# A change to a kernel

A Trainium2 kernel in raw Bass. Each change is traced through the code before it is run; then its result is given, and at the end why.

## The inputs

From the reference program:

~~~python
kernel_name = 'mk_metaformer_d1_conv_nchw128_570e5f'
~~~

The reference program's inputs, by name, type and shape:

~~~text
x: float32 [32, 128, 110, 110]
L0_conv_conv_w: float32 [1, 128, 7, 7]
L0_conv_conv_b: float32 [1]
L0_conv_bn_g: float32 [1]
L0_conv_bn_b: float32 [1]
L0_conv_bn_m: float32 [1]
L0_conv_bn_v: float32 [1]
L0_conv_w_qkv: float32 [384, 128]
L0_conv_b_qkv: float32 [384]
L0_conv_w_o: float32 [128, 128]
L0_conv_b_o: float32 [128]
L0_conv_ln1_g: float32 [128]
L0_conv_ln1_b: float32 [128]
L0_conv_w1: float32 [256, 128]
L0_conv_b1: float32 [256]
L0_conv_w2: float32 [128, 256]
L0_conv_b2: float32 [128]
L0_conv_ln2_g: float32 [128]
L0_conv_ln2_b: float32 [128]
L0_ffn_gate_w: float32 [64, 128]
L0_ffn_gate_b: float32 [64]
L0_ffn_weight1: float32 [64, 129, 512]
L0_ffn_weight2: float32 [64, 513, 128]
~~~

## The kernel

This version passes the check below. Parts that the changes do not touch are left out, as marked.

~~~python
import numpy as np
import concourse.bass as bass
from concourse import mybir
from contextlib import ExitStack
F32 = mybir.dt.float32
BF16 = mybir.dt.bfloat16
U32 = mybir.dt.uint32
ALU = mybir.AluOpType
ACT = mybir.ActivationFunctionType
AX = mybir.AxisListType
C = 128
H = 110
NPIX = H * H
# ... lines 14 to 16 left out
KTOK = 768
NCH = KTOK // 128
HALF = KTOK // 2
# ... lines 20 to 22 left out
E = 64
TOPE = 8
HID = 512
MAPS = NTAP + E
ROWS = NPIX + KTOK
# ... lines 28 to 34 left out
BR = 22
AR = 11
NA = H // AR
YD = 3
LG = 28
DVE_PER, ACT_PER = 800, 20
C_ID, C_ONE, C_LT, C_SH = 0, 128, 256, 384
# ... lines 42 to 47 left out
NCONST = C_RAMP + 7
# ... lines 49 to 72 left out
        self.eng, self.it, self.products = eng, it, {}
    def times(self, per):
        if per not in self.products:
# ... lines 76 to 78 left out
class Own:
    def __init__(self, eng, sem, k, per, before=0):
        self.eng, self.sem, self.per, self.before, self.n = eng, sem, per, before, 0
        self.times = k.times if isinstance(k, Round) else lambda per: k * per
    def step(self, ins):
        ins.then_inc(self.sem, 1)
        self.n += 1
    def wait(self):
        self.eng.wait_ge(self.sem, self.times(self.per) + (self.before + self.n))
    def link(self, ins):
        self.step(ins)
        self.wait()
    def pad(self):
        assert self.n < self.per, self.n
        self.eng.sem_inc(self.sem, self.per - self.n)
# ... lines 94 to 104 left out
def hold(eng, sem):
    eng.sem_inc(sem, 1)
def token_phase(nc, B, io, scr, outer):
    ctx = ExitStack()
    with ctx:
        def sb(name, shape, dt=F32):
            return ctx.enter_context(nc.sbuf_tensor(name, shape, dt))
        sem = outer["sem"]
        K = outer["K"]
        lists = outer["lists"]
# ... lines 115 to 117 left out
        table = scr["table"]
        logits = scr["logits"]
# ... lines 120 to 152 left out
        pix, stok, qtok, sd, rs, bh = [sb(n, [128, 6]) for n in ("pix", "stok", "qtok", "sd", "rs", "bh")]
        pixi = sb("pixi", [128, 6], U32)
        mv = sb("mv", [128, 6, 2])
        bs = sb("bs", [128, 6, 6])
# ... lines 157 to 165 left out
        OE = [sb(f"OE{i}", [128, HALF]) for i in range(2)]
# ... lines 167 to 176 left out
        XG, XP = [pmem[:, 768 * i:768 * (i + 1)].rearrange("p (c n) -> p c n", c=NCH) for i in (0, 1)]
# ... lines 178 to 201 left out
        S = {n: sem(n) for n in names}
        def at(k, per, n):
            return k[0].times(per) + (k[1] * per + n)
# ... lines 205 to 223 left out
        EQ_AT, SEL_AT = 38, 44
        YACT_AT = range(10, 34)
        block = ctx.enter_context(nc.Block())
# ... lines 227 to 241 left out
            def load(k, t):
                n = LAST_GROUP[t - 2] if t >= 2 else LAST_GROUP[t + NX - 2] - GROUPS
                sp.wait_ge(S["rows_ready"], at(k, GROUPS, GROUPS + n))
                m, row = CHUNK_ROWS[t], sum(CHUNK_ROWS[:t])
                sp.dma_start(XR[t % 2][:, 0:m * H],
                             io["x"][bass.ds(number(k), 1), :, row * H:(row + m) * H].rearrange("a c n -> (a c) n")
                             ).then_inc(x_in[t % 2], 16)
            def one(kd, ka, nxt):
                if kd is not None:
                    for t in range(2, NX):
                        load(kd, t)
                    for b in range(5):
                        if b < YD:
                            sp.wait_ge(S["y_rows"], at(kd, YD, b + 1))
                        else:
                            sp.wait_ge(S["y_rows_act"], at(kd, 5 - YD, b - YD + 1))
                        sp.dma_start(table[bass.ds(kd[0].times(ROWS) + b * BR * H, BR * H), :].rearrange("(h w) c -> w h c", w=H),
                                     XT[:, b * BR:(b + 1) * BR, :]).then_inc(S["y_stored"], 16)
                        sp.dma_start(scr["current"][b * BR * H:(b + 1) * BR * H, :].rearrange("(h w) c -> w h c", w=H),
                                     XT[:, b * BR:(b + 1) * BR, :]).then_inc(S["y_stored"], 16)
                if nxt is not None:
                    load(nxt, 0)
                    load(nxt, 1)
                if ka is not None:
                    sp.wait_ge(S["x1_ready"], at(ka, 1, 1))
                    sp.dma_start(table[bass.ds(ka[0].times(ROWS) + (NPIX - ROWS), KTOK), :].rearrange("(t p) c -> p t c", p=128),
                                 X1[:, :, :]).then_inc(S["tok_stored"], 16)
                    sp.wait_ge(S["sel_lg_ready"], at(ka, 1, 1))
                    sp.dma_start(logits[bass.ds(number(ka), 1), :, NPIX:ROWS].rearrange("a e n -> (a e) n"), LS
                                 ).then_inc(S["sel_lg_stored"], 16)
# ... lines 272 to 286 left out
        def _(pool):
            def one(it, kd, ka):
# ... lines 289 to 307 left out
                if kd is not None:
# ... lines 309 to 315 left out
                    for b in range(5):
                        rows = slice(b * BR, (b + 1) * BR)
# ... lines 318 to 336 left out
        def _(act):
            a_ = nc.scalar
# ... lines 339 to 341 left out
            def one(it, kd, ka):
                own = Own(act, act_own, it, ACT_PER)
# ... lines 344 to 350 left out
                def turned(ps, n):
# ... lines 352 to 356 left out
                def gate_logits(first, last):
                    for q in range(first, last):
# ... lines 359 to 366 left out
                        if q % 2:
                            rows = 8 if b < 13 else 6
# ... lines 369 to 381 left out
                if ka is not None:
                    turned(PS[0], 1)
                    act.wait_ge(S["qkv_ps"], at(ka, 3, 1))
                    a_.activation(F[0].rearrange("p (a n) -> p a n", a=2), halves(PS[1]), ACT.Identity, bias=bna[:, 3:4],
                                  scale=0.25).then_inc(S["qk_copied"], 1)
# ... lines 387 to 395 left out
                for n in range(48):
                    if kd is not None and n == GELU_AT:
                        act.wait_ge(S["conv_ready"], at(kd, 1, 1))
                        own.link(a_.activation(t0[:, :], PO[0][0:H, 0:H], ACT.Gelu, bias=bna[0:H, 2:3], scale=bna[0:H, 1:2]))
                        a_.activation(imp[:, :], t0[:, :], ACT.Exp, scale=-1.0).then_inc(S["gelu_exp_ready"], 1)
                    if kd is not None and n == SD2_AT:
                        act.wait_ge(S["var2_ready"], at(kd, 1, 1))
                        a_.activation(t0[:, :], gsc[:, :], ACT.Sqrt, bias=eps[0:H, 1:2]).then_inc(S["sd2_ready"], 1)
                    if kd is not None and n in YACT_AT:
                        first = YD * BR + (n - YACT_AT[0]) * (H - YD * BR) // len(YACT_AT)
                        last = YD * BR + (n + 1 - YACT_AT[0]) * (H - YD * BR) // len(YACT_AT)
# ... lines 407 to 412 left out
                    a_.activation(PR[n % 4][:, :, :], halves(PS[n % 2]), ACT.Exp).then_inc(S["exp_done"], 1)
# ... lines 414 to 433 left out
                if ka is not None:
# ... lines 435 to 437 left out
                    a_.activation(LS.rearrange("p (a n) -> p a n", a=2), halves(PS[0])[0:E], ACT.Identity,
                                  bias=bcol[0:E, 4:5]).then_inc(S["sel_lg_ready"], 1)
                own.pad()
            def heads_out(act, ka, g):
# ... lines 442 to 444 left out
                a_.activation(OE[g % 2][:, :], PD[g % 2][:, 0:HALF], ACT.Copy).then_inc(S["o_copied"], 1)
# ... lines 446 to 449 left out
        def _(dve):
# ... lines 451 to 460 left out
            dve.sem_inc(pool_ready, 1)
# ... lines 462 to 472 left out
            dve.sem_inc(S["setup_done"], 1)
            def one(it, kd, ka):
                own = Own(dve, dve_own, it, DVE_PER, before=DVE_PER)
# ... lines 476 to 481 left out
                def stats(src):
                    for c in range(NCH):
                        step(v.bn_stats(bs[:, c, :], src[:, c, :]))
                    own.wait()
# ... lines 486 to 492 left out
                def tokens():
# ... lines 494 to 496 left out
                    dve.wait_ge(S["tokens_in"], at(ka, 192, 192))
# ... lines 498 to 501 left out
                    own.wait()
# ... lines 503 to 510 left out
                    dve.sem_inc(S["qk_split"], 1)
# ... lines 512 to 526 left out
                def variance():
                    own.wait()
# ... lines 529 to 535 left out
                    v.tensor_tensor(var[:, :], var[:, :], t0[:, :], ALU.add).then_inc(S["var_ready"], 1)
                def scale_maps():
                    dve.wait_ge(S["sd_ready"], at(kd, 1, 1))
# ... lines 539 to 560 left out
                def search(i):
# ... lines 562 to 568 left out
                    v.tensor_reduce(cnt[:, 0:m], cmpb[:, 0:m, :], AX.X, ALU.add).then_inc(S["cnt_ready"], 1)
# ... lines 570 to 574 left out
                def masks():
                    step(v.tensor_scalar(eqx[:, 0:H], imp[:, :], thr[:, 0:1], None, ALU.is_equal))
                    link(v.tensor_scalar(gt[:, :], imp[:, :], thr[:, 0:1], None, ALU.is_gt))
                    v.tensor_reduce(eqx[:, H:H + 1], gt[:, :], AX.X, ALU.add).then_inc(S["eq_ready"], 1)
# ... lines 579 to 587 left out
                def list_operands():
# ... lines 589 to 607 left out
                    own.wait()
                    dve.sem_inc(S["ranks_ready"], 1)
# ... lines 610 to 616 left out
                def read_list():
# ... lines 618 to 625 left out
                    v.tensor_copy(lists[:, bass.ds(kd[0].times(6), 6)], pix[:, :]).then_inc(S["rows_known"], 1)
                def norm_stats(n):
                    stats(U)
                    dve.sem_inc(S["u_var"], 1)
                def norm(gi, n):
# ... lines 631 to 634 left out
                    own.wait()
# ... lines 636 to 650 left out
                for n in range(48):
                    if A:
                        dve.wait_ge(S["max_ps"], at(ka, 48, n + 1))
                        v.tensor_reduce(mx[:, n:n + 1], halves(PS[n % 2]), AX.XY, ALU.max).then_inc(S["max_read"], 1)
# ... lines 655 to 660 left out
                if A:
# ... lines 662 to 666 left out
                    v.tensor_tensor(m3[:, 2, :], mr[:, :], m3[:, 1, :], ALU.subtract).then_inc(S["max_split"], 1)
# ... lines 668 to 703 left out
                if A:
# ... lines 705 to 710 left out
                    dve.sem_inc(S["tokens_ready"], 1)
# ... lines 712 to 715 left out
        def _(pe):
            t = nc.tensor
            pe.sem_inc(S["rows_ready"], GROUPS)
            pe.wait_ge(wloaded, NLOADS * 16)
            t.matmul(PO[0][:, 0:MAPS], K[:, C_ONE:C_ONE + 128], WG[:, :], start=True, stop=True).then_inc(wsummed, 1)
            pe.wait_ge(S["setup_done"], 1)
            def one(it, kd, ka):
# ... lines 723 to 787 left out
                def weigh(m):
                    g, kc = m // 6, m % 6
                    pe.wait_ge(S["exp_done"], at(ka, 48, 2 * m + 2))
# ... lines 791 to 844 left out
                for n in range(48):
# ... lines 846 to 855 left out
                    if n >= 2:
                        pe.wait_ge(S["exp_done"], at(ka, 48, n - 1))
# ... lines 858 to 884 left out
                if A:
                    pe.wait_ge(S["h_ready"], at(ka, 2, 2))
                    for c in range(NCH):
# ... lines 888 to 900 left out
                    project(PS[0], WG[:, NTAP:MAPS], S["sel_lg_ps"])
                if D:
                    pe.wait_ge(S["rows_known"], at(kd, 1, 1))
                if A:
                    pe.wait_ge(S["sel_lg_ready"], at(ka, 1, 1))
            rounds(pe, one)
def pick_phase(nc, B, io, scr, outer):
    ctx = ExitStack()
# ... lines 909 to 976 stand in the diff
            once = Own(dve, own_sem, 0, PER)
# ... lines 978 to 1028 stand in the diff
        def sb(name, shape, dt=F32):
            return ctx.enter_context(nc.sbuf_tensor(name, shape, dt))
        sem = outer["sem"]
        K, PT = outer["K"], outer["PT"]
        PTv = PT[:, :].rearrange("d (b e) -> d e b", e=E)
        W1S = [sb(f"W1S{i}", [C, 4, HID]) for i in range(2)]
        W1B = [sb(f"W1B{i}", [1, 4, HID]) for i in range(2)]
        W2S = [sb(f"W2S{i}", [128, 4, 4, C]) for i in range(2)]
        W2B = [sb(f"W2B{i}", [1, 4, C]) for i in range(2)]
# ... lines 1038 to 1041 left out
        psH = [outer["psum"][i] for i in range(2)]
        psT = [outer["psum"][2 + i] for i in range(2)]
        psO = [outer["psum2"][i][:, 0, :] for i in range(2)]
        w_in = [sem(f"w_in{i}") for i in range(2)]
        S = {n: sem("ex_" + n) for n in "zeroed picked h_ps h_ready hT_ps hT_ready o_ps o_ready stored0 stored1".split()}
        at = lambda k, per, n: k * per + n
        block = ctx.enter_context(nc.Block())
        NG = E // 4
        @block.sync
        def _(sp):
            sp.sem_inc(S["o_ps"], 2)
            with sp.Fori(0, NG // 2) as i:
                for u in range(2):
                    sp.wait_ge(S["o_ps"], at(i, 2, u + 1))
                    e = i * 8 + 4 * u
                    sp.dma_start(W1S[u][:, :, :], io["weight1"][bass.ds(e, 4), 0:C, :].rearrange("e d n -> d e n")
                                 ).then_inc(w_in[u], 16)
                    sp.dma_start(W1B[u][:, :, :], io["weight1"][bass.ds(e, 4), C:C + 1, :].rearrange("e d n -> d e n")
                                 ).then_inc(w_in[u], 16)
                    for c in range(4):
                        sp.dma_start(W2S[u][:, :, c, :], io["weight2"][bass.ds(e, 4), c * 128:(c + 1) * 128, :].rearrange(
                            "e p n -> p e n")).then_inc(w_in[u], 16)
                    sp.dma_start(W2B[u][:, :, :], io["weight2"][bass.ds(e, 4), HID:HID + 1, :].rearrange("e d n -> d e n")
                                 ).then_inc(w_in[u], 16)
        @block.gpsimd
        def _(pool):
            with pool.Fori(0, NG // 2) as i:
                for u in range(2):
                    pool.wait_ge(S["o_ready"], at(i, 2, u + 1))
                    hold(pool, outer["pool_held"])
                    for j in range(4):
                        pool.dma_start(scr["expert_out"][:, bass.ds(i * 8 + 4 * u + j, 1), :].rearrange("b a c -> b (a c)"),
                                       OS[u][32 * j:32 * j + B, :]).then_inc(S[f"stored{u}"], 16)
            for u in range(2):
                pool.wait_ge(S[f"stored{u}"], NG // 2 * 64)
        @block.vector
        def _(dve):
            v = nc.vector
            for u in range(2):
                v.memset(PTE[u][:, :, :], 0.0).then_inc(S["zeroed"], 1)
            dve.wait_ge(S["zeroed"], 2)
            with dve.Fori(0, NG // 2) as i:
                for u in range(2):
                    dve.wait_ge(S["o_ps"], at(i, 2, u + 1))
                    v.tensor_copy(PTE[u][:, :, 0:B], PTv[:, bass.ds(i * 8 + 4 * u, 4), :]).then_inc(S["picked"], 1)
                for u in range(2):
                    dve.wait_ge(S["hT_ps"], at(i, 2, u + 1))
                    v.tensor_copy(HST[u][:, :, :], psT[u][:, :].rearrange("p (c n) -> p c n", c=4)).then_inc(S["hT_ready"], 1)
                    dve.wait_ge(S["o_ps"], at(i, 2, u + 3))
                    v.tensor_copy(OS[u][:, :], psO[u][:, 0:C]).then_inc(S["o_ready"], 1)
                for u in range(2):
                    dve.wait_ge(S[f"stored{u}"], at(i, 64, 64))
        @block.scalar
        def _(act):
            with act.Fori(0, NG // 2) as i:
                for u in range(2):
                    act.wait_ge(S["h_ps"], at(i, 2, u + 1))
                    nc.scalar.activation(HS[u][:, :], psH[u][:, :], ACT.Gelu).then_inc(S["h_ready"], 1)
        @block.tensor
        def _(pe):
            t = nc.tensor
            ones = K[0:1, C_ONE:C_ONE + 32]
            with pe.Fori(0, NG // 2) as i:
                for u in range(2):
                    pe.wait_ge(w_in[u], at(i, 7 * 16, 7 * 16))
                    pe.wait_ge(S["picked"], at(i, 2, u + 1))
# ... lines 1108 to 1112 left out
                for u in range(2):
                    pe.wait_ge(S["h_ready"], at(i, 2, u + 1))
                    for c in range(4):
                        ins = t.transpose(psT[u][:, c * 128:(c + 1) * 128], HS[u][:, c * 128:(c + 1) * 128],
                                          K[:, C_ID:C_ID + 128])
                    ins.then_inc(S["hT_ps"], 1)
                    pe.wait_ge(S["hT_ready"], at(i, 2, u + 1))
                    for c in range(4):
                        for j in range(4):
                            t.matmul(psO[u][32 * j:32 * j + 32, 0:C], HST[u][:, c, 32 * j:32 * j + 32], W2S[u][:, j, c, :],
                                     start=(c == 0), stop=False)
                    for j in range(4):
# ... lines 1125 to 1131 stand in the diff
            return ctx.enter_context(nc.sbuf_tensor(name, shape, dt))
        sem = outer["sem"]
        K, topv, rows, lists = outer["K"], outer["topv"], outer["rows"], outer["lists"]
        table = scr["table"]
        OE = sb("sOE", [128, C])
        XG = sb("sXG", [128, TOPE, C])
        WK = sb("WK", [128, TOPE, C])
        DG = sb("DG", [128, TOPE, 128])
        IR = sb("IR", [128, TOPE, 128])
        EQ = sb("EQ", [128, TOPE, TOPE, 128])
        EL = sb("EL", [128, TOPE, 128])
        rk, tv, dup = sb("rk", [128, TOPE]), sb("tv", [128, TOPE]), sb("dup", [128, TOPE])
        ri = sb("sri", [128, TOPE], U32)
        T6 = [sb(f"T6{s}", [128, NCH, C]) for s in range(2)]
# ... lines 1146 to 1179 stand in the diff
                    pool.indirect_dma_start(table[:, :], bass.IndirectOffsetOnAxis(ap=li[:, n:n + 1], axis=0),
# ... lines 1181 to 1319 stand in the diff
            "sem": lambda name: ctx.enter_context(nc.semaphore(name)),
            "K": ctx.enter_context(nc.sbuf_tensor("K", [128, NCONST], F32)),
            "lists": ctx.enter_context(nc.sbuf_tensor("lists", [128, B * NCH], U32)),
            "topv": ctx.enter_context(nc.sbuf_tensor("topv", [128, B // 2 * TOPE], F32)),
            "rows": ctx.enter_context(nc.sbuf_tensor("rows", [128, B // 2 * TOPE], F32)),
# ... lines 1325 to 1331 stand in the diff
        nc.disable_value_cache = False
# ... lines 1333 to 1340 stand in the diff
    def g(name):
        return np.asarray(inputs[name])
    x = g("x")
    B = x.shape[0]
    b_qkv, b1 = g("L0_conv_b_qkv"), g("L0_conv_b1")
    arrays = {
        "x": x.reshape(B, C, NPIX), "conv_w": g("L0_conv_conv_w").reshape(C, NTAP), "gateT": g("L0_ffn_gate_w").T,
        "wqkvT": g("L0_conv_w_qkv").T, "woT": g("L0_conv_w_o").T, "w1T": g("L0_conv_w1").T, "w2T": g("L0_conv_w2").T,
        "bq": b_qkv[:C], "bk": b_qkv[C:2 * C], "bv": b_qkv[2 * C:], "b_o": g("L0_conv_b_o"),
# ... lines 1350 to 1357 left out
    io = {n: nc.dram_tensor("in_" + n, a.shape, F32, kind="ExternalInput").ap() for n, a in arrays.items()}
    io["out"] = nc.dram_tensor("out", (B, C, NPIX), F32, kind="ExternalOutput").ap()
    scr = {
        "parts": nc.dram_tensor("parts", (2, C, 3, KTOK), BF16, kind="Internal").ap(),
        "current": nc.dram_tensor("current", (NPIX, C), F32, kind="Internal").ap(),
        "table": nc.dram_tensor("table", (B * ROWS, C), F32, kind="Internal").ap(),
        "logits": nc.dram_tensor("logits", (B, E, ROWS), F32, kind="Internal").ap(),
        "picked": nc.dram_tensor("picked", (B // 2 * 128, TOPE * C), F32, kind="Internal").ap(),
        "expert_out": nc.dram_tensor("expert_out", (B, E, C), F32, kind="Internal").ap(),
    }
    build(nc, B, io, scr)
    r = _run(nc, [{"in_" + n: a for n, a in arrays.items()}], core_ids=[0])
    return r.results[0]["out"].reshape(B, C, H, H)
~~~

## The check

Each version is built for the chip and then run in the instruction-level simulator with its race detector on. The run must end, and the outputs must be finite and agree with the reference within bounds. A version can fail by a data race, a semaphore race, a deadlock, NaN or inf, wrong values, a read of memory that it has not written, or a refusal by the build. The simulator fills memory that was never written with NaN and refuses most reads of bytes that still belong to an earlier tile.

## Change 1, to the kernel above

~~~diff
--- before.py
+++ after.py
@@ -909,68 +909,99 @@
     with ctx:
         def sb(name, shape, dt=F32):
             return ctx.enter_context(nc.sbuf_tensor(name, shape, dt))
+        def two(name, shape, dt=F32):
+            return [sb(f"{name}{u}", shape, dt) for u in range(2)]
         sem = outer["sem"]
         K, topv, rows, PT = outer["K"], outer["topv"], outer["rows"], outer["PT"]
-        L = [sb(f"L{u}", [128, ROWS]) for u in range(2)]
+        L = two("L", [128, ROWS])
         ex = sb("ex", [128, ROWS], BF16)
-        mval, pv8, pbase, eps5 = sb("mval", [128, TOPE]), sb("pv8", [128, TOPE]), sb("pbase", [128, 1]), sb("eps5", [128, 1])
-        nmax, z, rz = sb("nmax", [128, 1]), sb("z", [128, 1]), sb("rz", [128, 1])
+        mval, pv8, XG = two("mval", [128, TOPE]), two("pv8", [128, TOPE]), two("XG", [128, TOPE, C])
+        nmax, z, ri = two("nmax", [128, 1]), two("z", [128, 1]), two("ri", [128, TOPE], U32)
+        pbase, eps5, rz = sb("pbase", [128, 1]), sb("eps5", [128, 1]), sb("rz", [128, 1])
         mi = sb("mi", [128, TOPE], U32)
-        ri = sb("ri", [128, TOPE], U32)
         rf = sb("rf", [128, TOPE])
-        XG = sb("XG", [128, TOPE, C])
         XN = sb("XN", [128, TOPE, C])
         bs = sb("pbs", [128, TOPE, 6])
         bh = sb("pbh", [128, TOPE])
         mv = sb("pmv", [128, TOPE, 2])
-        sd, rs = sb("psd", [128, TOPE]), sb("prs", [128, TOPE])
-        pooled = sb("pooled", [128, C])
-        ps = outer["psum"][0]
+        sd, rs, shift = sb("psd", [128, TOPE]), sb("prs", [128, TOPE]), sb("pshift", [128, TOPE])
+        ps = [outer["psum"][u] for u in range(2)]
         own_sem = sem("pick_own")
-        S = {n: sem("pick_" + n) for n in """l_in max_ready exp_done idx_ready rows_in kept var_ready sd_ready
-            pooled_ready turned pair_done""".split()}
+        l_in = [sem(f"pick_l_in{u}") for u in range(2)]
+        S = {n: sem("pick_" + n) for n in """max_ready exp_done idx_ready rows_in kept var_ready sd_ready
+            scale_ready scaled summed""".split()}
         at = lambda k, per, n: k * per + n
         PER = 60
+        PAIRS = B // 2
         block = ctx.enter_context(nc.Block())
         @block.sync
         def _(sp):
-            sp.sem_inc(S["pair_done"], 2)
-            with sp.Fori(0, B // 4) as j:
-              for u in range(2):
-                i = j * 2 + u
-                sp.wait_ge(S["pair_done"], at(i, 1, 1))
-                sp.dma_start(L[u][:, :],
-                             scr["logits"][bass.ds(i * 2, 2), :, :].rearrange("a e n -> (a e) n")).then_inc(S["l_in"], 16)
-                sp.wait_ge(S["l_in"], at(i, 16, 16))
+            def load(j, u):
+                sp.dma_start(L[u][:, :], scr["logits"][bass.ds((j * 2 + u) * 2, 2), :, :].rearrange("a e n -> (a e) n")
+                             ).then_inc(l_in[u], 16)
+            def keep(i, u):
+                sp.wait_ge(S["rows_in"], at(i, 16 * TOPE, 16 * TOPE))
                 hold(sp, outer["sp_held"])
+                sp.dma_start(scr["picked"][bass.ds(i * 128, 128), :], XG[u][:, :, :].rearrange("p k c -> p (k c)")
+                             ).then_inc(S["kept"], 16)
+            for u in range(2):
+                load(0, u)
+            with sp.Fori(0, PAIRS // 2 - 1) as j:
+                for u in range(2):
+                    i = j * 2 + u
+                    sp.wait_ge(S["idx_ready"], at(i, 1, 1))
+                    sp.wait_ge(S["exp_done"], at(i, 1, 2))
+                    load(j + 1, u)
+                    keep(i, u)
+            for u in range(2):
+                keep(PAIRS - 2 + u, u)
+            sp.wait_ge(S["kept"], 16 * PAIRS)
         @block.gpsimd
         def _(pool):
-            with pool.Fori(0, B // 4) as j:
-              for u in range(2):
-                i = j * 2 + u
+            def gather(i, u, first):
                 pool.wait_ge(S["idx_ready"], at(i, 1, 1))
+                if not first:
+                    pool.wait_ge(S["kept"], at(i, 16, -16))
+                    pool.wait_ge(S["scaled"], at(i, 1, -1))
                 hold(pool, outer["pool_held"])
                 for n in range(TOPE):
-                    pool.indirect_dma_start(XG[:, n, :], None, scr["table"][:, :],
-                                            bass.IndirectOffsetOnAxis(ap=ri[:, n:n + 1], axis=0)
+                    pool.indirect_dma_start(XG[u][:, n, :], None, scr["table"][:, :],
+                                            bass.IndirectOffsetOnAxis(ap=ri[u][:, n:n + 1], axis=0)
                                             ).then_inc(S["rows_in"], 16)
-                pool.wait_ge(S["rows_in"], at(i, 16 * TOPE, 16 * TOPE))
-                hold(pool, outer["pool_held"])
-                pool.dma_start(scr["picked"][bass.ds(i * 128, 128), :], XG[:, :, :].rearrange("p k c -> p (k c)")
-                               ).then_inc(S["kept"], 16)
-            pool.wait_ge(S["kept"], 16 * (B // 2))
+            for u in range(2):
+                gather(u, u, True)
+            with pool.Fori(1, PAIRS // 2) as j:
+                for u in range(2):
+                    gather(j * 2 + u, u, False)
+            pool.wait_ge(S["rows_in"], PAIRS * 16 * TOPE)
         @block.scalar
         def _(act):
-            with act.Fori(0, B // 4) as j:
-              for u in range(2):
-                i = j * 2 + u
+            a_ = nc.scalar
+            act.sem_inc(S["exp_done"], 1)
+            def front(i, u):
                 act.wait_ge(S["max_ready"], at(i, 1, 1))
-                nc.scalar.activation(pv8[:, :], mval[:, :], ACT.Exp, bias=nmax[:, 0:1])
-                nc.scalar.activation(ex[:, :], L[u][:, :], ACT.Exp, bias=nmax[:, 0:1],
-                                     accum_out=z[:, 0:1]).then_inc(S["exp_done"], 1)
+                act.wait_ge(S["exp_done"], at(i, 1, 1))
+                a_.activation(pv8[u][:, :], mval[u][:, :], ACT.Exp, bias=nmax[u][:, 0:1])
+                a_.activation(ex[:, :], L[u][:, :], ACT.Exp, bias=nmax[u][:, 0:1],
+                              accum_out=z[u][:, 0:1]).then_inc(S["exp_done"], 1)
+            def back(i, u):
                 act.wait_ge(S["var_ready"], at(i, 1, 1))
-                nc.scalar.activation(sd[:, :], mv[:, :, 1], ACT.Sqrt, bias=eps5[:, 0:1]).then_inc(S["sd_ready"], 1)
-                act.wait_ge(S["exp_done"], at(i, 1, 1))
+                a_.activation(sd[:, :], mv[:, :, 1], ACT.Sqrt, bias=eps5[:, 0:1]).then_inc(S["sd_ready"], 1)
+                act.wait_ge(S["scale_ready"], at(i, 1, 1))
+                for n in range(TOPE):
+                    ins = a_.activation(XN[:, n, :], XG[u][:, n, :], ACT.Identity, bias=shift[:, n:n + 1], scale=rs[:, n:n + 1])
+                ins.then_inc(S["scaled"], 1)
+                act.wait_ge(S["summed"], at(i, 1, 1))
+                a_.activation(PT[:, bass.ds(i * 128, 128)], ps[u][:, 0:128], ACT.Copy)
+            front(0, 0)
+            front(1, 1)
+            back(0, 0)
+            with act.Fori(1, PAIRS // 2) as j:
+                for u in range(2):
+                    front(j * 2 + u, u)
+                    back(j * 2 + u - 1, 1 - u)
+            back(PAIRS - 1, 1)
+            act.wait_ge(S["exp_done"], PAIRS + 1)
         @block.vector
         def _(dve):
             v = nc.vector
@@ -978,51 +1009,66 @@
             once.step(v.memset(eps5[:, :], 1e-5))
             once.link(v.tensor_copy(pbase[:, :], K[:, C_S1:C_S1 + 1]))
             once.pad()
-            with dve.Fori(0, B // 4) as j:
-              for u in range(2):
-                i = j * 2 + u
-                own = Own(dve, own_sem, i, PER, before=PER)
+            def maxima(own, j, u, i):
+                dve.wait_ge(l_in[u], at(j, 16, 16))
+                hold(dve, outer["dve_held"])
+                own.link(v.max(mval[u][:, :], L[u][:, :]))
+                v.tensor_scalar(nmax[u][:, :], mval[u][:, 0:1], -1.0, None, ALU.mult).then_inc(S["max_ready"], 1)
+            def places(own, i, u):
                 link, step = own.link, own.step
-                Li = L[u][:, :]
-                dve.wait_ge(S["l_in"], at(i, 16, 16))
-                hold(dve, outer["dve_held"])
-                link(v.max(mval[:, :], Li))
-                v.tensor_scalar(nmax[:, :], mval[:, 0:1], -1.0, None, ALU.mult).then_inc(S["max_ready"], 1)
-                link(v.max_index(mi[:, :], mval[:, :], Li))
+                link(v.max_index(mi[:, :], mval[u][:, :], L[u][:, :]))
                 link(v.tensor_copy(rf[:, :], mi[:, :]))
                 link(v.tensor_scalar(rf[:, :], rf[:, :], pbase[:, 0:1], None, ALU.add))
                 step(v.tensor_scalar(pbase[:, :], pbase[:, :], 2.0 * ROWS, None, ALU.add))
                 step(v.tensor_copy(rows[:, bass.ds(i * TOPE, TOPE)], rf[:, :]))
-                v.tensor_copy(ri[:, :], rf[:, :]).then_inc(S["idx_ready"], 1)
-                dve.wait_ge(S["exp_done"], at(i, 1, 1))
-                link(v.reciprocal(rz[:, :], z[:, :]))
-                link(v.tensor_scalar(pv8[:, :], pv8[:, :], rz[:, 0:1], None, ALU.mult))
-                step(v.tensor_copy(topv[:, bass.ds(i * TOPE, TOPE)], pv8[:, :]))
+                v.tensor_copy(ri[u][:, :], rf[:, :]).then_inc(S["idx_ready"], 1)
+            def moments(own, i, u):
+                link, step = own.link, own.step
+                dve.wait_ge(S["exp_done"], at(i, 1, 2))
+                link(v.reciprocal(rz[:, :], z[u][:, :]))
+                link(v.tensor_scalar(pv8[u][:, :], pv8[u][:, :], rz[:, 0:1], None, ALU.mult))
+                step(v.tensor_copy(topv[:, bass.ds(i * TOPE, TOPE)], pv8[u][:, :]))
                 dve.wait_ge(S["rows_in"], at(i, 16 * TOPE, 16 * TOPE))
                 for n in range(TOPE):
-                    step(v.bn_stats(bs[:, n, :], XG[:, n, :]))
+                    step(v.bn_stats(bs[:, n, :], XG[u][:, n, :]))
                 own.wait()
                 combine(v, own, mv, bs, bh)
                 dve.sem_inc(S["var_ready"], 1)
+            def scales(own, i, u):
+                link = own.link
                 dve.wait_ge(S["sd_ready"], at(i, 1, 1))
                 link(v.reciprocal(rs[:, :], sd[:, :]))
-                link(v.tensor_tensor(rs[:, :], rs[:, :], pv8[:, :], ALU.mult))
-                for n in range(TOPE):
-                    step(v.tensor_scalar(XN[:, n, :], XG[:, n, :], mv[:, n, 0:1], rs[:, n:n + 1], ALU.subtract, ALU.mult))
-                own.wait()
-                v.tensor_reduce(pooled[:, :], XN[:, :, :].rearrange("p k c -> p c k"), AX.X, ALU.add
-                                ).then_inc(S["pooled_ready"], 1)
-                dve.wait_ge(S["turned"], at(i, 1, 1))
-                v.tensor_copy(PT[:, bass.ds(i * 128, 128)], ps[:, 0:128]).then_inc(S["pair_done"], 1)
+                link(v.tensor_tensor(rs[:, :], rs[:, :], pv8[u][:, :], ALU.mult))
+                v.scalar_tensor_tensor(shift[:, :], mv[:, :, 0], -1.0, rs[:, :], ALU.mult, ALU.mult
+                                       ).then_inc(S["scale_ready"], 1)
+                dve.wait_ge(S["scaled"], at(i, 1, 1))
+            def one(j, u, first, last=False):
+                i = j * 2 + u
+                own = Own(dve, own_sem, i, PER, before=PER)
+                if not last:
+                    maxima(own, j, u, i)
+                if not first:
+                    moments(own, i - 1, 1 - u)
+                if not last:
+                    places(own, i, u)
+                if not first:
+                    scales(own, i - 1, 1 - u)
                 own.pad()
-                dve.wait_ge(S["kept"], at(i, 16, 16))
+            one(0, 0, True)
+            one(0, 1, False)
+            with dve.Fori(1, PAIRS // 2) as j:
+                for u in range(2):
+                    one(j, u, False)
+            one(PAIRS // 2, 0, False, True)
         @block.tensor
         def _(pe):
-            with pe.Fori(0, B // 4) as j:
-              for u in range(2):
-                i = j * 2 + u
-                pe.wait_ge(S["pooled_ready"], at(i, 1, 1))
-                nc.tensor.transpose(ps[:, 0:128], pooled[:, :], K[:, C_ID:C_ID + 128]).then_inc(S["turned"], 1)
+            with pe.Fori(0, PAIRS // 2) as j:
+                for u in range(2):
+                    pe.wait_ge(S["scaled"], at(j * 2 + u, 1, 1))
+                    for n in range(TOPE):
+                        ins = nc.tensor.matmul(ps[u][:, 0:128], XN[:, n, :], K[:, C_ID:C_ID + 128],
+                                               start=(n == 0), stop=(n == TOPE - 1))
+                    ins.then_inc(S["summed"], 1)
 def expert_phase(nc, B, io, scr, outer):
     ctx = ExitStack()
     with ctx:
@@ -1125,7 +1171,7 @@
                         ins = t.matmul(psO[u][32 * j:32 * j + 32, 0:C], ones, W2B[u][:, j, :], start=False, stop=True)
                     ins.then_inc(S["o_ps"], 1)
                 pe.wait_ge(S["o_ready"], at(i, 2, 2))
-def scatter_phase(nc, B, io, scr, outer):
+def finish_phase(nc, B, io, scr, outer):
     ctx = ExitStack()
     with ctx:
         def sb(name, shape, dt=F32):
@@ -1146,34 +1192,67 @@
         li = sb("li", [128, 2 * NCH], U32)
         own_sem = sem("sc_own")
         S = {n: sem("sc_" + n) for n in """loaded diag_ready spread_ps eq_ready sums_ps rows_ready scattered
-            tokens_in tokens_out tokens_done""".split()}
+            tokens_in tokens_out tokens_done turned copied0 copied1 copied2""".split()}
         at = lambda k, per, n: k * per + n
         PER = 60
+        PAIRS = B // 2
         psA = outer["psum2"][0]
         psB = outer["psum2"][1]
-        psC = outer["psum"][0]
+        psC = outer["psum"][3]
+        NT, PX = 11, 10
+        TWO = 2 * NT
+        RING = 7
+        FT = [sb(f"FT{i}", [H, PX, C]) for i in range(RING)]
+        OT = [sb(f"OT{i}", [C, H, PX]) for i in range(RING)]
+        PARTS = [(0, 4), (4, 4), (8, 2)]
+        NP = len(PARTS)
+        ps = [outer["psum"][i] for i in range(NP)]
+        f_in = [sem(f"f_in{i}") for i in range(RING)]
+        f_out = [sem(f"f_out{i}") for i in range(RING)]
+        USES = [len(range(i, TWO, RING)) for i in range(RING)]
+        EQ_AT, EL_AT, SUM_AT, ADD_AT = 1, 5, 6, 11
         block = ctx.enter_context(nc.Block())
+        def move(fn, n, part):
+            a, m = PARTS[part]
+            return fn(OT[n % RING][:, :, a:a + m].rearrange("c p a -> c a p"),
+                      ps[part][:, 0:m * H].rearrange("c (a p) -> c a p", a=m))
         @block.sync
         def _(sp):
-            with sp.Fori(0, B // 2) as i:
-                sp.dma_start(OE[:, :], scr["expert_out"][bass.ds(i * 2, 2), :, :].rearrange("a e c -> (a e) c")
+            def picked(k):
+                sp.dma_start(OE[:, :], scr["expert_out"][bass.ds(k * 2, 2), :, :].rearrange("a e c -> (a e) c")
                              ).then_inc(S["loaded"], 16)
-                sp.dma_start(XG[:, :, :].rearrange("p k c -> p (k c)"), scr["picked"][bass.ds(i * 128, 128), :]
+                sp.dma_start(XG[:, :, :].rearrange("p k c -> p (k c)"), scr["picked"][bass.ds(k * 128, 128), :]
                              ).then_inc(S["loaded"], 16)
-                sp.wait_ge(S["scattered"], at(i, 16 * TOPE, 16 * TOPE))
-                for s in range(2):
-                    sp.dma_start(T6[s][:, :, :], table[bass.ds(i * 2 * ROWS + s * ROWS + NPIX, KTOK), :].rearrange(
-                        "(t p) c -> p t c", p=128)).then_inc(S["tokens_in"], 16)
+            def one(k, more):
+                sp.wait_ge(S["scattered"], at(k, 16 * TOPE, 16 * TOPE))
+                sp.wait_ge(S["tokens_out"], at(k, 2 * NCH * 16, 2 * NCH * 16))
+                if more:
+                    picked(k + 1)
+                for n in range(TWO):
+                    s, tile = n // NT, n % NT
+                    before = n - RING if n >= RING else RING * (USES[n] - 1) + n - TWO
+                    sp.wait_ge(S["turned"], at(k, NP * TWO, NP * (TWO + before + 1)))
+                    sp.dma_start(FT[n % RING][:, :, :], table[bass.ds(k * 2 * ROWS + s * ROWS + tile * H * PX, H * PX), :
+                                                              ].rearrange("(p a) c -> p a c", a=PX)).then_inc(f_in[n % RING], 16)
+            picked(0)
+            with sp.Fori(0, PAIRS - 1) as k:
+                one(k, True)
+            one(PAIRS - 1, False)
         @block.gpsimd
         def _(pool):
             pool.sem_inc(S["tokens_done"], 1)
-            with pool.Fori(0, B // 2) as i:
+            with pool.Fori(0, PAIRS) as i:
                 pool.wait_ge(S["rows_ready"], at(i, 1, 1))
                 hold(pool, outer["pool_held"])
                 for n in range(TOPE):
                     pool.indirect_dma_start(table[:, :], bass.IndirectOffsetOnAxis(ap=ri[:, n:n + 1], axis=0),
                                             XG[:, n, :], None, bounds_check=B * ROWS - 1, oob_is_err=False
                                             ).then_inc(S["scattered"], 16)
+                pool.wait_ge(S["scattered"], at(i, 16 * TOPE, 16 * TOPE))
+                hold(pool, outer["pool_held"])
+                for s in range(2):
+                    pool.dma_start(T6[s][:, :, :], table[bass.ds(i * 2 * ROWS + s * ROWS + NPIX, KTOK), :].rearrange(
+                        "(t p) c -> p t c", p=128)).then_inc(S["tokens_in"], 16)
                 pool.wait_ge(S["tokens_in"], at(i, 32, 32))
                 hold(pool, outer["pool_held"])
                 for n in range(2 * NCH):
@@ -1181,139 +1260,134 @@
                                             T6[n // NCH][:, n % NCH, :], None).then_inc(S["tokens_out"], 16)
                 pool.wait_ge(S["tokens_out"], at(i, 2 * NCH * 16, 2 * NCH * 16))
                 pool.sem_inc(S["tokens_done"], 1)
-            pool.wait_ge(S["scattered"], B // 2 * 16 * TOPE)
-            pool.wait_ge(S["tokens_out"], B // 2 * 2 * NCH * 16)
+        @block.scalar
+        def _(act):
+            for r in range(RING):
+                act.sem_inc(f_out[r], 16)
+            for part in (0, 2):
+                act.sem_inc(S[f"copied{part}"], 1)
+            def store(k, n):
+                s, tile = n // NT, n % NT
+                for part in range(NP):
+                    act.wait_ge(S[f"copied{part}"], at(k, TWO, n + 2))
+                hold(act, outer["act_held"])
+                act.dma_start(io["out"][bass.ds(k * 2 + s, 1), :, tile * H * PX:(tile + 1) * H * PX].rearrange(
+                    "b c n -> (b c) n"), OT[n % RING][:, :, :].rearrange("c p a -> c (p a)")).then_inc(f_out[n % RING], 16)
+            with act.Fori(0, PAIRS) as k:
+                for n in range(TWO):
+                    act.wait_ge(f_out[n % RING], at(k, USES[n % RING] * 16, 16 * (n // RING) + 16))
+                    for part in (0, 2):
+                        act.wait_ge(S["turned"], at(k, NP * TWO, NP * (TWO + n) + part + 1))
+                        move(lambda o, i: nc.scalar.activation(o, i, ACT.Copy), n, part).then_inc(S[f"copied{part}"], 1)
+                    if n:
+                        store(k, n - 1)
+                store(k, TWO - 1)
+            for r in range(RING):
+                act.wait_ge(f_out[r], 16 + PAIRS * USES[r] * 16)
         @block.vector
         def _(dve):
             v = nc.vector
-            with dve.Fori(0, B // 2) as i:
-                own = Own(dve, own_sem, i, PER)
+            dve.sem_inc(S["copied1"], 1)
+            def operands(own, k):
                 link, step = own.link, own.step
-                step(v.tensor_copy(rk[:, :], rows[:, bass.ds(i * TOPE, TOPE)]))
-                link(v.tensor_copy(tv[:, :], topv[:, bass.ds(i * TOPE, TOPE)]))
+                step(v.tensor_copy(rk[:, :], rows[:, bass.ds(k * TOPE, TOPE)]))
+                link(v.tensor_copy(tv[:, :], topv[:, bass.ds(k * TOPE, TOPE)]))
                 v.tensor_tensor(DG[:, :, :], bc(K[:, C_ID:C_ID + 128], [128, TOPE, 128], 1), bc(rk[:, :], [128, TOPE, 128], 2),
                                 ALU.mult).then_inc(S["diag_ready"], 1)
-                dve.wait_ge(S["loaded"], at(i, 32, 32))
+                dve.wait_ge(S["loaded"], at(k, 32, 32))
                 for n in range(TOPE):
                     step(v.tensor_scalar(WK[:, n, :], OE[:, :], tv[:, n:n + 1], None, ALU.mult))
-                dve.wait_ge(S["spread_ps"], at(i, 1, 1))
-                link(v.tensor_copy(IR[:, :, :].rearrange("p (a k) n -> p a (k n)", a=2), psA[:, :, :]))
-                for n in range(TOPE):
-                    step(v.tensor_scalar(EQ[:, n, :, :], IR[:, :, :], rk[:, n:n + 1], None, ALU.is_equal))
+            def spread(own, k):
+                dve.wait_ge(S["spread_ps"], at(k, 1, 1))
+                own.link(v.tensor_copy(IR[:, :, :].rearrange("p (a k) n -> p a (k n)", a=2), psA[:, :, :]))
+            def equal(own, first, last):
+                for n in range(first, last):
+                    own.step(v.tensor_scalar(EQ[:, n, :, :], IR[:, :, :], rk[:, n:n + 1], None, ALU.is_equal))
+            def earlier(own):
                 own.wait()
                 for n in range(TOPE):
-                    step(v.tensor_tensor(EL[:, n, :], EQ[:, n, n, :], K[:, C_LT:C_LT + 128], ALU.mult))
+                    own.step(v.tensor_tensor(EL[:, n, :], EQ[:, n, n, :], K[:, C_LT:C_LT + 128], ALU.mult))
                 own.wait()
                 dve.sem_inc(S["eq_ready"], 1)
-                dve.wait_ge(S["sums_ps"], at(i, 1, 1))
+            def add(own, k):
+                link, step = own.link, own.step
+                dve.wait_ge(S["sums_ps"], at(k, 1, 1))
                 link(v.tensor_tensor(XG[:, :, :].rearrange("p (a k) c -> p a (k c)", a=2),
                                      XG[:, :, :].rearrange("p (a k) c -> p a (k c)", a=2), psB[:, :, :], ALU.add))
                 link(v.tensor_scalar(dup[:, :], psC[:, 0:TOPE], 0.5, FAR, ALU.is_ge, ALU.mult))
                 link(v.tensor_tensor(dup[:, :], dup[:, :], rk[:, :], ALU.add))
-                dve.wait_ge(S["tokens_done"], at(i, 1, 1))
-                step(v.tensor_copy(li[:, :], lists[:, bass.ds(i * 2 * NCH, 2 * NCH)]))
+                dve.wait_ge(S["tokens_done"], at(k, 1, 1))
+                step(v.tensor_copy(li[:, :], lists[:, bass.ds(k * 2 * NCH, 2 * NCH)]))
                 link(v.tensor_copy(ri[:, :], dup[:, :]))
                 dve.sem_inc(S["rows_ready"], 1)
-                own.pad()
+            def one(k, out, nxt):
+                own = Own(dve, own_sem, k, PER, before=PER) if nxt is not None and out else Own(dve, own_sem, 0, PER)
+                for n in range(TWO):
+                    if nxt is not None:
+                        if n == 0:
+                            operands(own, nxt)
+                        if n == EQ_AT:
+                            spread(own, nxt)
+                        if EQ_AT <= n < EQ_AT + 4:
+                            equal(own, 2 * (n - EQ_AT), 2 * (n - EQ_AT) + 2)
+                        if n == EL_AT:
+                            earlier(own)
+                        if n == ADD_AT:
+                            add(own, nxt)
+                    if out:
+                        dve.wait_ge(S["turned"], at(k, NP * TWO, NP * (TWO + n) + 2))
+                        dve.wait_ge(f_out[n % RING], at(k, USES[n % RING] * 16, 16 * (n // RING) + 16))
+                        move(v.tensor_copy, n, 1).then_inc(S["copied1"], 1)
+                if nxt is not None:
+                    own.pad()
+            one(0, False, 0)
+            with dve.Fori(0, PAIRS - 1) as k:
+                one(k, True, k + 1)
+            one(PAIRS - 1, True, None)
         @block.tensor
         def _(pe):
             t = nc.tensor
-            with pe.Fori(0, B // 2) as i:
-                pe.wait_ge(S["diag_ready"], at(i, 1, 1))
+            pe.sem_inc(S["turned"], NP * TWO)
+            def spread(k):
+                pe.wait_ge(S["diag_ready"], at(k, 1, 1))
                 for a in range(2):
                     ins = t.matmul(psA[:, a, :], K[:, C_ONE:C_ONE + 128],
                                    DG[:, 4 * a:4 * a + 4, :].rearrange("p k n -> p (k n)"), start=True, stop=True)
                 ins.then_inc(S["spread_ps"], 1)
-                pe.wait_ge(S["eq_ready"], at(i, 1, 1))
-                for m in range(TOPE):
+            def sums(k, first, last):
+                if first == 0:
+                    pe.wait_ge(S["eq_ready"], at(k, 1, 1))
+                for m in range(first, last):
                     for n in range(TOPE):
                         t.matmul(psB[:, m // 4, (m % 4) * 128:(m % 4) * 128 + 128], EQ[:, n, m, :], WK[:, n, :],
                                  start=(n == 0), stop=(n == TOPE - 1))
+            def repeats(k):
                 for m in range(TOPE):
                     for n in range(m):
                         t.matmul(psC[:, m:m + 1], EQ[:, n, m, :], K[:, C_ONE:C_ONE + 1], start=(n == 0), stop=False)
                     ins = t.matmul(psC[:, m:m + 1], EL[:, m, :], K[:, C_ONE:C_ONE + 1], start=(m == 0), stop=True)
                 ins.then_inc(S["sums_ps"], 1)
-def output_phase(nc, B, io, scr, outer):
-    ctx = ExitStack()
-    with ctx:
-        def sb(name, shape, dt=F32):
-            return ctx.enter_context(nc.sbuf_tensor(name, shape, dt))
-        sem = outer["sem"]
-        K = outer["K"]
-        NT, PX = 11, 10
-        RING = 4
-        FT = [sb(f"FT{i}", [H, PX, C]) for i in range(RING)]
-        OT = [sb(f"OT{i}", [C, H, PX]) for i in range(RING)]
-        parts = [(0, 4), (4, 4), (8, 2)]
-        ps = [[outer["psum2"][i][:, 0, :], outer["psum2"][i][:, 1, :], outer["psum"][i][:, :]] for i in range(2)]
-        f_in = [sem(f"f_in{i}") for i in range(RING)]
-        f_out = [sem(f"f_out{i}") for i in range(RING)]
-        S = {n: sem("out_" + n) for n in "turned act_copied dve_copied".split()}
-        at = lambda k, per, n: k * per + n
-        block = ctx.enter_context(nc.Block())
-        TWO = 2 * NT
-        USES = [len(range(i, TWO, RING)) for i in range(RING)]
-        def table_rows(k, s, tile):
-            return scr["table"][bass.ds(k * 2 * ROWS + s * ROWS + tile * H * PX, H * PX), :].rearrange(
-                "(p a) c -> p a c", a=PX)
-        def copies(eng, k, fn, name, mine):
-            for n in range(TWO):
-                eng.wait_ge(S["turned"], at(k, TWO, TWO + n + 1))
-                if n >= RING:
-                    eng.wait_ge(f_out[n % RING], at(k, USES[n % RING] * 16, 16 * (n // RING)))
-                for part in mine(n):
-                    a, m = parts[part]
-                    ins = fn(OT[n % RING][:, :, a:a + m].rearrange("c p a -> c a p"),
-                             ps[n % 2][part][:, 0:m * H].rearrange("c (a p) -> c a p", a=m))
-                ins.then_inc(S[name], 1)
-            for i in range(RING):
-                eng.wait_ge(f_out[i], at(k, USES[i] * 16, USES[i] * 16))
-        @block.sync
-        def _(sp):
-            with sp.Fori(0, B // 2) as k:
+            def one(k, out, nxt):
                 for n in range(TWO):
-                    s, tile = n // NT, n % NT
-                    before = n - RING if n >= RING else RING * (USES[n] - 1) + n - TWO
-                    sp.wait_ge(S["turned"], at(k, TWO, TWO + before + 1))
-                    sp.dma_start(FT[n % RING][:, :, :], table_rows(k, s, tile)).then_inc(f_in[n % RING], 16)
-        @block.gpsimd
-        def _(pool):
-            with pool.Fori(0, B // 2) as k:
-                for n in range(TWO):
-                    s, tile = n // NT, n % NT
-                    pool.wait_ge(S["act_copied"], at(k, TWO, TWO + n + 1))
-                    pool.wait_ge(S["dve_copied"], at(k, TWO, TWO + n + 1))
-                    hold(pool, outer["pool_held"])
-                    pool.dma_start(io["out"][bass.ds(k * 2 + s, 1), :, tile * H * PX:(tile + 1) * H * PX].rearrange(
-                        "b c n -> (b c) n"), OT[n % RING][:, :, :].rearrange("c p a -> c (p a)")).then_inc(f_out[n % RING], 16)
-            for i in range(RING):
-                pool.wait_ge(f_out[i], B // 2 * USES[i] * 16)
-        @block.scalar
-        def _(act):
-            act.sem_inc(S["act_copied"], TWO)
-            with act.Fori(0, B // 2) as k:
-                copies(act, k, lambda o, i: nc.scalar.activation(o, i, ACT.Copy), "act_copied",
-                       lambda n: (0,) if n % 2 else (0, 2))
-        @block.vector
-        def _(dve):
-            dve.sem_inc(S["dve_copied"], TWO)
-            with dve.Fori(0, B // 2) as k:
-                copies(dve, k, lambda o, i: nc.vector.tensor_copy(o, i), "dve_copied",
-                       lambda n: (1, 2) if n % 2 else (1,))
-        @block.tensor
-        def _(pe):
-            pe.sem_inc(S["turned"], TWO)
-            with pe.Fori(0, B // 2) as k:
-                for n in range(TWO):
-                    pe.wait_ge(f_in[n % RING], at(k, USES[n % RING] * 16, 16 * (n // RING + 1)))
-                    pe.wait_ge(S["act_copied"], at(k, TWO, TWO + n - 1))
-                    pe.wait_ge(S["dve_copied"], at(k, TWO, TWO + n - 1))
-                    for part, (a, m) in enumerate(parts):
-                        for j in range(m):
-                            ins = nc.tensor.transpose(ps[n % 2][part][:, j * H:(j + 1) * H], FT[n % RING][:, a + j, :],
-                                                      K[0:H, C_ID:C_ID + H])
-                    ins.then_inc(S["turned"], 1)
+                    if out:
+                        pe.wait_ge(f_in[n % RING], at(k, USES[n % RING] * 16, 16 * (n // RING + 1)))
+                        for part, (a, m) in enumerate(PARTS):
+                            pe.wait_ge(S[f"copied{part}"], at(k, TWO, n + 1))
+                            for j in range(m):
+                                ins = t.transpose(ps[part][:, j * H:(j + 1) * H], FT[n % RING][:, a + j, :],
+                                                  K[0:H, C_ID:C_ID + H])
+                            ins.then_inc(S["turned"], 1)
+                    if nxt is not None:
+                        if n == 0:
+                            spread(nxt)
+                        if SUM_AT <= n < SUM_AT + 4:
+                            sums(nxt, 2 * (n - SUM_AT), 2 * (n - SUM_AT) + 2)
+                        if n == SUM_AT + 4:
+                            repeats(nxt)
+            one(0, False, 0)
+            with pe.Fori(0, PAIRS - 1) as k:
+                one(k, True, k + 1)
+            one(PAIRS - 1, True, None)
 def build(nc, B, io, scr):
     with ExitStack() as ctx:
         outer = {
@@ -1325,7 +1399,7 @@
             "psum2": [ctx.enter_context(nc.psum_tensor(f"pair{i}", [128, 2, 512], F32)) for i in range(2)],
             "psum": [ctx.enter_context(nc.psum_tensor(f"bank{i}", [128, 512], F32)) for i in range(4)],
         }
-        for name in ("pool_held", "pe_held", "sp_held", "dve_held"):
+        for name in ("pool_held", "pe_held", "sp_held", "dve_held", "act_held"):
             outer[name] = outer["sem"](name)
         nc.disable_value_cache = True
         token_phase(nc, B, io, scr, outer)
@@ -1333,8 +1407,7 @@
         outer["PT"] = ctx.enter_context(nc.sbuf_tensor("PT", [C, B * E], F32))
         pick_phase(nc, B, io, scr, outer)
         expert_phase(nc, B, io, scr, outer)
-        scatter_phase(nc, B, io, scr, outer)
-        output_phase(nc, B, io, scr, outer)
+        finish_phase(nc, B, io, scr, outer)
 def kernel(**inputs):
     import concourse.bacc as _bacc
     from concourse.bass_utils import run_bass_kernel_spmd as _run
~~~

### Trace

1. The diff in order.
- Pick phase, tiles: `mval`, `pv8`, `XG`, `nmax`, `z`, `ri` become pairs. `shift` is new, and `pooled` goes. `ps` becomes `psum[0]` and `psum[1]`. `l_in` becomes two semaphores, while `rows_in` and `kept` stay single.
- Pick sync: prefetches `L[u]`, and takes over the store of `XG[u]` to `picked`, counted on `kept`.
- Pick pool: gathers into `XG[u]`, waiting on `kept` and `scaled` from the third pair on.
- Pick scalar, vector, tensor: split into front/back and maxima/moments/places/scales. Normalisation moves to ScalarE, and the sum over eight moves to accumulating matmuls.
- Finish phase: scatter and output merge, pair k's output running beside pair k+1's scatter. Ring of 7, `turned` counted per part, `copied0..2`, stores from the scalar queue, and `psC` moved to `psum[3]`.
- Build: adds `act_held` and calls `finish_phase`.

2. `L[u]` reuse. `load(j + 1, u)` follows `idx_ready` at i+1 and `exp_done` at i+2. The initial `act.sem_inc(S["exp_done"], 1)` makes i+2 mean that exponentials 0..i are done. `idx_ready` comes after the linked `max_index`. Both readers have finished. Each `l_in[u]` has one load in flight: the next is issued only after `exp_done` of the same slot, which needs `max_ready`, which needs `l_in[u]`. Closed.

3. `mval`, `nmax`, `z`, `pv8` at pair 2, slot 0. VectorE's `one` for pair 1 runs `moments(0)` (waits `exp_done >= 2`) and `scales(0)` (last use of `pv8[0]`) before `maxima` of pair 2. ScalarE's `front(2)` waits `max_ready >= 3`. Closed. `ex` is shared, and `exp_done >= i+1` orders each rewrite.

4. ScalarE normalisation: `bias=shift`, `scale=rs`, with `shift` = -mean*rs, gives (x-mean)*rs as before. Operands are [128,1] fp32 in SBUF, which is legal. Both `rs` and `sd` are rewritten only after `scaled` and `scale_ready` respectively. `XN` is rewritten by `back(i)` after `summed >= i` in `back(i-1)`. Closed.

5. PSUM in pick. Eight matmuls with `start=(n == 0)` sum `XN[:, n, :].T` against the identity, giving [C,128], the shape the old transpose gave. `ps[u]` is rewritten by pair i after `scaled >= i+1`. ScalarE increments that after its copy of pair i-2, and the Trainium skill's PSUM page states that ScalarE's queue is strict FIFO. Bank order holds.

6. `rows_in` is shared by the gathers. Can gather i+1 contribute before gather i has landed? Gather i+1 needs `idx_ready >= i+2`, from `places(i+1)`. VectorE reaches that only after `moments(i)`, which waits `rows_in >= 128(i+1)`. Only one pair's gathers are in flight, and the wait is for their full sum. Closed.

7. `kept` is shared by the stores. Can store i-1 contribute while store i-2 is in flight? The writer is `keep(i, u)`: `sp.wait_ge(S["rows_in"], at(i, 16 * TOPE, 16 * TOPE))`, then `dma_start(... XG[u] ...).then_inc(S["kept"], 16)`. The reader is `pool.wait_ge(S["kept"], at(i, 16, -16))`, a threshold of 16(i-1).
First trips by hand:
- i=0: after `rows_in >= 128`, sync issues store 0 from `XG[0]`.
- i=1: sync waits `idx_ready >= 2`, `exp_done >= 3`, then `rows_in >= 256`, and issues store 1 from `XG[1]`. Nothing on sync waits for `kept`.
- Gather 1 was called with `first=True`, so it has no wait on `kept` either. VectorE no longer waits on it: the old `dve.wait_ge(S["kept"], at(i, 16, 16))` went with the removed lines.
- Gather 2 waits `kept >= 16`, meant as "store 0 has landed". Its `idx_ready >= 3` follows `rows_in >= 256`, the very condition that releases store 1, so both stores may be in flight at this wait.

8. Could queue order rescue step 7? The Trainium skill's DMA page says completion is not FIFO per issuing engine. It also says that, with two DMAs in flight on one semaphore, a threshold for the first can be passed by the second's early engine increments. Store 1's engines may supply part of the 16 while one engine of store 0 still reads `XG[0]`.
The companion `pool.wait_ge(S["scaled"], at(i, 1, -1))` is `scaled >= 1` here. It orders ScalarE's reads of `XG[0]`, not the store's.
In a middle trip, i=6, the threshold is 80 and store 5 may be issued while store 4 is in flight. That is the same exposure. The last wait, `kept >= 16 * PAIRS`, is a full sum and is sound. The unsound wait needs a third pair: the loop `Fori(1, PAIRS // 2)` provides it whenever `PAIRS` is at least 4. `B = x.shape[0]` is 32, so `PAIRS` is 16.

9. Finish, ring counts. `USES` is [4,3,3,3,3,3,3]. For n=0, `before` = 7*3-22 = -1, so the load waits `turned >= 66k+63+3 = 66k+66`, all of the previous pair with the initial 66. For n=1, `before` = -7, threshold 66k+48, tile 15. PE waits `copied >= 22k+n+1`, tile n-1 with the initial 1. Stores wait 22k+n+2. `f_out` starts at 16, and tile 7 waits 32, after store 0. Each slot has one transfer in flight. Closed.

10. Finish, operands. `XG` and `OE` for k+1 load after `scattered` and `tokens_out` of k. `EQ`, `WK` and `DG` are rewritten after `sums_ps` and `spread_ps` of the previous pair. `psC` in bank 3 is apart from the output banks 0..2. `add(k)` waits `tokens_done >= k+1`, so `ri` and `li` are free.

11. Finish, table. Loads of pair k's rows overlap the scatter into pair k+1's rows. Intended rows are disjoint; how the detector sizes an indirect write is not shown. Left as a lesser doubt.

12. Weighing. Most slot reuse closes. The exception is the single `kept`: from the third pair's gather on, increments of two unordered stores can meet the same threshold, and the overwrite of `XG[u]` can follow from it. It lies in the pick phase, ahead of the finish doubt. The forecast is a semaphore race on `kept`, with the data race on `XG` as its consequence.

Verdict before the run: it fails with a semaphore race (chance of passing: 12 in 100).

### Result

The version failed with a semaphore race.

~~~text
SemaphoreRace: Pool (I-8442) waits for semaphore $187 pick_kept >= 16, which can be met by SP (I-8338) (incremented it to 16) and also by SP (I-8362) (incremented it to 32): on hardware the wait may pass after either.
~~~

## Trying a fix

Steps 7 and 8 found this fault. Pool's `pick_kept >= 16` is gather 2's wait; the increments to 16 and 32 match stores 0 and 1, both issued from sync's `keep`. A repair needs one count per slot of `XG`.

~~~diff
--- before.py
+++ after.py
@@ -929,5 +929,6 @@
         own_sem = sem("pick_own")
         l_in = [sem(f"pick_l_in{u}") for u in range(2)]
-        S = {n: sem("pick_" + n) for n in """max_ready exp_done idx_ready rows_in kept var_ready sd_ready
+        kept = [sem(f"pick_kept{u}") for u in range(2)]
+        S = {n: sem("pick_" + n) for n in """max_ready exp_done idx_ready rows_in var_ready sd_ready
             scale_ready scaled summed""".split()}
         at = lambda k, per, n: k * per + n
@@ -944,5 +945,5 @@
                 hold(sp, outer["sp_held"])
                 sp.dma_start(scr["picked"][bass.ds(i * 128, 128), :], XG[u][:, :, :].rearrange("p k c -> p (k c)")
-                             ).then_inc(S["kept"], 16)
+                             ).then_inc(kept[u], 16)
             for u in range(2):
                 load(0, u)
@@ -956,11 +957,13 @@
             for u in range(2):
                 keep(PAIRS - 2 + u, u)
-            sp.wait_ge(S["kept"], 16 * PAIRS)
+            for u in range(2):
+                sp.wait_ge(kept[u], PAIRS // 2 * 16)
         @block.gpsimd
         def _(pool):
-            def gather(i, u, first):
+            def gather(j, u, first):
+                i = j * 2 + u
                 pool.wait_ge(S["idx_ready"], at(i, 1, 1))
                 if not first:
-                    pool.wait_ge(S["kept"], at(i, 16, -16))
+                    pool.wait_ge(kept[u], at(j, 16, 0))
                     pool.wait_ge(S["scaled"], at(i, 1, -1))
                 hold(pool, outer["pool_held"])
@@ -970,8 +973,8 @@
                                             ).then_inc(S["rows_in"], 16)
             for u in range(2):
-                gather(u, u, True)
+                gather(0, u, True)
             with pool.Fori(1, PAIRS // 2) as j:
                 for u in range(2):
-                    gather(j * 2 + u, u, False)
+                    gather(j, u, False)
             pool.wait_ge(S["rows_in"], PAIRS * 16 * TOPE)
         @block.scalar
~~~

At trip j, `kept[u] >= 16 * j` needs every earlier store from `XG[u]`. The next store on that count follows `rows_in` of the gather behind this very wait, so one transfer per count is in flight. The final waits take both full sums. One more semaphore is allocated, and `$187` leaves room. The larger risk is a fault hidden in the finish phase, where pair k's table loads run beside the indirect writes of pair k+1. Chance of passing: 73 in 100.

The patched version passed the check.

The run confirms that a count per slot of `XG` closes the race and that the finish phase hid no second fault in this check; the patched version was not run on a chip. The patch cures the fault and keeps both stores free to overlap. "A repair needs one count per slot" is too strong: with `kept` left single, a wait on sync for the store before, placed ahead of each new store, would also order them and lose that overlap.

## Why change 1 failed

The message reports a case of the rule on the Trainium skill's DMA page: when two DMAs are in flight on one semaphore, early engine increments of the second can fill the count meant for the first.

Before the change, VectorE ended each pair with `dve.wait_ge(S["kept"], at(i, 16, 16))`, so one store was in flight at a time.

By that page a chip would be exposed too: gather 2 could overwrite `XG[0]` under store 0 and put wrong rows in `picked` (not run).

The trace in hindsight. The forecast of a semaphore race on `kept` was right; the data race on `XG`, named as its consequence, was not reported. Step 7 decided it, and step 8 supplied the completion rule.

Step 7 rested on a third pair; the message's wait at 16 shows that trip exists. Step 6 holds: the patched version leaves `rows_in` single and passed. Step 11's doubt is settled for this check, since the patched version leaves the finish phase as the change wrote it, and no race was reported there.

To carry over. When a change drops a wait between DMAs that count on one semaphore, as here with the stores of a tile that became a pair, check whether two of them can now be in flight while a wait on that semaphore counts only the earlier one. Such a wait is safe if the later DMA is ordered after the wait, or after the increments that the wait counts.
